# A change to a kernel

A Trainium2 kernel in raw Bass. Each change is traced through the code before it is run; then its result is given, and at the end why.

## The inputs

From the reference program:

~~~python
kernel_name = 'mk_gnn_resnorm_d4_gnn_r32_247f32'
~~~

The reference program's inputs, by name, type and shape:

~~~text
x: float32 [3125, 256]
src: int32 [50000]
dst: int32 [50000]
edge_type_3: int32 [50000]
node_type_4: int32 [3125]
L0_gnn_Wl0: float32 [256, 128]
L0_gnn_Wr0: float32 [256, 128]
L0_gnn_att0: float32 [2, 64]
L0_gnn_b0: float32 [128]
L0_gnn_Wl1: float32 [128, 256]
L0_gnn_Wr1: float32 [128, 256]
L0_gnn_att1: float32 [2, 128]
L0_gnn_b1: float32 [256]
L1_gnn_W: float32 [256, 256]
L1_gnn_attn_l: float32 [1, 8, 32]
L1_gnn_attn_r: float32 [1, 8, 32]
L2_gnn_W_Q: float32 [3, 4, 8, 32, 32]
L2_gnn_W_K: float32 [3, 4, 8, 32, 32]
L2_gnn_W_V: float32 [3, 4, 8, 32, 32]
L2_gnn_W_E: float32 [3, 3, 8, 32, 32]
L2_gnn_mu: float32 [3, 8, 3]
L2_gnn_Wo: float32 [3, 256, 256]
L2_gnn_bo: float32 [3, 256]
L2_gnn_ln1_g: float32 [3, 256]
L2_gnn_ln1_b: float32 [3, 256]
L2_gnn_ln2_g: float32 [3, 256]
L2_gnn_ln2_b: float32 [3, 256]
L2_gnn_w1: float32 [3, 256, 1024]
L2_gnn_b1: float32 [3, 1024]
L2_gnn_w2: float32 [3, 1024, 256]
L2_gnn_b2: float32 [3, 256]
L2_gnn_out_g: float32 [256]
L2_gnn_out_b: float32 [256]
L3_gnn_W1: float32 [256, 1024]
L3_gnn_b1: float32 [1024]
L3_gnn_gamma: float32 [1024]
L3_gnn_beta: float32 [1024]
L3_gnn_W2: float32 [1024, 256]
L3_gnn_b2: float32 [256]
~~~

## The kernel

This version passes the check below. Parts that the changes do not touch are left out, as marked.

~~~python
from contextlib import ExitStack
import concourse.bass as bass
from concourse import mybir
F32 = mybir.dt.float32
I32 = mybir.dt.int32
BF16 = mybir.dt.bfloat16
ALU = mybir.AluOpType
ACT = mybir.ActivationFunctionType
AX = mybir.AxisListType.X
RMAX = bass.bass_isa.ReduceOp.max
P = 128
N, D, E = 3125, 256, 50000
NT = -(-N // P)
NLAST = N - (NT - 1) * P
NP = NT * P
GT = 2
GRP = (E + N + NT * (GT * P - 1)) // (GT * P)
BT = 16
BG = BT // GT
NB = -(-GRP // BG)
T = NB * BT
H = 8
# ... lines 23 to 26 left out
BIG = 2.0 ** 100
PADSEG, PADLOC, PADDST = 9999.0, 999.0, 4000
LH = 64
# ... lines 30 to 32 left out
        self.sem, self.base = handle, 0
    def at(self, n):
        return self.base + n
def ds(start, n):
    return bass.ds(start, n)
def needed(n):
    return not isinstance(n, int) or n > 0
def gnn_kernel(nc, A, out):
    ctx = ExitStack()
    with ctx:
# ... lines 43 to 49 left out
        tab_l2, tab_l3 = dram("tab_l2", (3 * NP, 2 * D)), dram("tab_l3", (NP, D))
        residual = dram("residual", (NP, D))
# ... lines 52 to 55 left out
        ident = sb("ident", [P, P])
# ... lines 57 to 63 left out
        slot_loc = sb("slot_loc", [P, T])
        slot_bar = sb("slot_bar", [P, T])
# ... lines 66 to 69 left out
        type_of = sb("type_of", [P, NT])
        X = sb("X", [P, NT, D])
        acc = sb("acc", [P, NT, 272])
        arena = sb("arena", [P, 24640])
        QTAB = 2 * BT * 512
        qtab = arena[:, QTAB:QTAB + NT * D].rearrange("p (j c) -> p j c", j=NT)
        small = sb("small", [P, 256])
        PS = [ctx.enter_context(nc.psum_tensor(f"bank{i}", [P, 512], F32)) for i in range(8)]
        loaded = sig("loaded")
        step = sig("step")
        made = sig("made")
        converted = sig("converted")
        tick = sig("tick")
        multiplied = sig("multiplied")
# ... lines 84 to 92 left out
                def _(pool):
                    pool.iota(ii, pattern=[[1, P]], base=0, channel_multiplier=0).then_inc(made.sem, 1)
                    pool.iota(pi, pattern=[[1, 1]], base=0, channel_multiplier=1).then_inc(made.sem, 1)
# ... lines 96 to 98 left out
                    def link(op):
                        nonlocal n
                        n += 1
                        op.then_inc(step.sem, 1)
                        dve.wait_ge(step.sem, step.at(n))
# ... lines 104 to 150 left out
        before = arena[:, R0 + 3584:R0 + 4096].bitcast(BF16).rearrange("p (a u c) -> p a u c", a=2, u=QC)
# ... lines 152 to 160 left out
        turned = sig("turned")
        turned_sb = sig("turned_sb")
        paired = sig("paired")
        masked = sig("masked")
# ... lines 165 to 216 left out
                    def link(op):
                        nonlocal n
                        n += 1
                        op.then_inc(step.sem, 1)
                        dve.wait_ge(step.sem, step.at(n))
# ... lines 222 to 268 left out
                    def link(op):
                        nonlocal n
                        n += 1
                        op.then_inc(step.sem, 1)
                        dve.wait_ge(step.sem, step.at(n))
# ... lines 274 to 324 left out
                def _(pool):
                    pool.iota(group_f, pattern=[[1, GRP]], base=0, channel_multiplier=0,
                              allow_small_or_imprecise_dtypes=True).then_inc(made.sem, 1)
# ... lines 328 to 354 left out
        marks = {}
# ... lines 356 to 464 left out
                            def link(op):
                                nonlocal n
                                n += 1
                                op.then_inc(step.sem, 1)
                                dve.wait_ge(step.sem, step.at(5 * x.batch + n))
# ... lines 470 to 608 left out
                def _(pe):
                    pe.wait_ge(loaded.sem, loaded.at(16))
                    for q in range(4):
                        pe.transpose(PS[0][0:q4, q * P:q * P + P], slots[:, q * q4:(q + 1) * q4, 2], ident[:, :])\
                          .then_inc(multiplied.sem, 1)
# ... lines 614 to 638 left out
                def _(pe):
                    pe.wait_ge(loaded.sem, loaded.at(160))
                    for k in range(2):
                        pe.matmul(PS[k][:, 0:T], ones[0:1, :], ends[:, k, :], start=True, stop=True)\
                          .then_inc(multiplied.sem, 1)
# ... lines 644 to 646 left out
                    def link(op):
                        nonlocal n
                        n += 1
                        op.then_inc(step.sem, 1)
                        dve.wait_ge(step.sem, step.at(n))
# ... lines 652 to 687 left out
        TAIL = QTAB + NT * D
# ... lines 689 to 706 left out
        S = {n: sig(n) for n in names}
        arrived = [[sig(f"arrived{a}{k}") for k in range(BG)] for a in range(2)]
        def edge_pass(kind, table, width):
            gin, gatv2, gat, hgt = (kind == k for k in ("gin", "gatv2", "gat", "hgt"))
            cw = {"gatv2": width, "gat": H, "hgt": D, "gin": 0}[kind]
            C = width // H if gatv2 else D // H
# ... lines 713 to 975 left out
                        def link(op):
                            nonlocal linked
                            linked += 1
                            op.then_inc(S["mid"].sem, 1)
                            dve.wait_ge(S["mid"].sem, S["mid"].at(MID * x.batch + linked))
# ... lines 981 to 1117 left out
        hbuf = arena[:, 4096:4096 + NT * D].rearrange("p (j c) -> p j c", j=NT)
        stage = arena[:, 10496:10496 + 2 * 3 * 512].rearrange("p (a c) -> p a c", a=2)
# ... lines 1120 to 1123 left out
        stats = sb("stats", [P, 256])
        ln = sb("ln", [P, 6 * NT])
        flat = "p j c -> p (j c)"
        D_ = {n: sig("d_" + n) for n in ("in", "turned", "turned_sb", "product", "act_out", "dve_out", "tmp",
                                         "hidden", "hidden_sb", "biased", "stats", "normed", "keys", "keys_sb", "typed", "values")}
        stored = [sig("stored0"), sig("stored1")]
# ... lines 1130 to 1145 left out
                def _(sp):
                    with nc.allow_non_contiguous_dma(reason="small weights, once"):
                        for dst, src in pairs[0::2]:
                            sp.dma_start(dst, src).then_inc(loaded.sem, 16)
                    sp.wait_ge(loaded.sem, loaded.at(16 * len(pairs)))
                @block.scalar
                def _(act):
                    with nc.allow_non_contiguous_dma(reason="small weights, once"):
                        for dst, src in pairs[1::2]:
                            act.dma_start(dst, src).then_inc(loaded.sem, 16)
# ... lines 1156 to 1159 left out
                def _(dve):
                    n = 0
                    def link(op):
                        nonlocal n
                        n += 1
                        op.then_inc(step.sem, 1)
                        dve.wait_ge(step.sem, step.at(n))
                    f(dve, link)
                    marks["step"] = n
# ... lines 1169 to 1172 left out
                def _(act):
                    for out_, in_, func in calls:
                        act.activation(out_, in_, func).then_inc(straight.sem, 1)
# ... lines 1176 to 1182 left out
        def layer_norm(gain=None, bias=None, stats_made=False, apply=True):
# ... lines 1184 to 1215 left out
        def project(src, kb, rhs, n, act_out=None, dve_out=None, dve_ops=1, table=None, width=0, bias=None):
# ... lines 1217 to 1224 left out
                            dve.wait_ge(D_["turned"].sem, D_["turned"].at(j - 1))
                        dve.tensor_copy(xin[:, a, 0:kb * P], src(j)).then_inc(D_["in"].sem, 1)
                    def give(j, a):
                        dve.wait_ge(D_["product"].sem, D_["product"].at(j + 1))
                        if act_out:
                            dve.wait_ge(D_["act_out"].sem, D_["act_out"].at(j + 1))
# ... lines 1231 to 1238 left out
                        dve.wait_ge(D_["dve_out"].sem, D_["dve_out"].at(j + 1))
                        block_stats(dve, j).then_inc(D_["stats"].sem, 1)
# ... lines 1241 to 1244 left out
                        dve.wait_ge(D_["stats"].sem, D_["stats"].at(NT))
                @block.tensor
                def _(pe):
                    def turn(j, a):
                        pe.wait_ge(D_["in"].sem, D_["in"].at(j + 1))
                        if needed(j - 1):
                            pe.wait_ge(D_["turned_sb"].sem, D_["turned_sb"].at(j - 1))
                        for k in range(kb):
                            op = pe.transpose(turned[a][:, k * P:k * P + P], xin[:, a, k * P:k * P + P], ident[:, :])
                        op.then_inc(D_["turned"].sem, 1)
                    def multiply(j, a):
                        pe.wait_ge(D_["turned_sb"].sem, D_["turned_sb"].at(j + 1))
                        if act_out:
                            if needed(j - 1):
                                pe.wait_ge(D_["act_out"].sem, D_["act_out"].at(j - 1))
                        if dve_out:
                            if needed(dve_ops * (j - 1)):
                                pe.wait_ge(D_["dve_out"].sem, D_["dve_out"].at(dve_ops * (j - 1)))
# ... lines 1263 to 1265 left out
                        op.then_inc(D_["product"].sem, 1)
# ... lines 1267 to 1269 left out
                    def turn(j, a):
                        act.wait_ge(D_["turned"].sem, D_["turned"].at(j + 1))
                        if needed(j - 1):
                            act.wait_ge(D_["product"].sem, D_["product"].at(j - 1))
                        act.activation(xT[:, a, 0:kb * P], turned[a], ACT.Copy).then_inc(D_["turned_sb"].sem, 1)
                    def give(j, a):
                        act.wait_ge(D_["product"].sem, D_["product"].at(j + 1))
                        if table is not None:
                            wait_stored(act, j, a)
                        act_out(act, j, a, prod[a]).then_inc(D_["act_out"].sem, 1)
# ... lines 1280 to 1285 left out
                                sp.wait_ge(D_["act_out"].sem, D_["act_out"].at(j + 1))
# ... lines 1287 to 1289 left out
                                    sp.wait_ge(D_["dve_out"].sem, D_["dve_out"].at(dve_ops * (j + 1)))
# ... lines 1291 to 1320 left out
        def layer_0():
# ... lines 1322 to 1331 left out
                    .then_inc(D_["dve_out"].sem, 1), table=tab_l0a, width=128)
            edge_pass("gatv2", tab_l0a, 128)
            def denominator(C):
                def f(dve, link, av, inv):
                    link(dve.tensor_scalar(inv, av[:, :, :, C], 1e-30, None, ALU.max))
                    link(dve.reciprocal(inv, inv))
                return f
# ... lines 1339 to 1346 left out
            project(lambda j: hbuf[:, j, 0:128], 1, w[:, :, 256:768], 512,
                    act_out=lambda act, j, a, ps: act.activation(stage[:, a, 0:256], ps[:, 0:256], ACT.Copy),
                    dve_out=lambda dve, j, a, ps: dve.tensor_copy(qtab[:, j, :], ps[:, 256:512])
                    .then_inc(D_["dve_out"].sem, 1), table=tab_l0b, width=256)
            edge_pass("gatv2", tab_l0b, 256)
            def close(dve, link):
                normalised(33, 32, denominator(32))(dve, link)
                link(dve.tensor_tensor(hbuf[:, :, :], hbuf[:, :, :], over_blocks(vecs[:, 256:512]), ALU.add))
                link(dve.tensor_tensor(X[:, :, :], X[:, :, :], hbuf[:, :, :], ALU.add))
            vector_phase(close)
            layer_norm()
        def layer_1():
# ... lines 1359 to 1363 left out
            with nc.Block() as block:
                @block.tensor
                def _(pe):
                    for k in range(2):
                        for o in range(2):
                            pe.transpose(PS[0][:, k * D + o * P:k * D + o * P + P], w_in[:, o, k * P:k * P + P],
                                         ident[:, :]).then_inc(multiplied.sem, 1)
                @block.vector
                def _(dve):
                    dve.wait_ge(multiplied.sem, multiplied.at(4))
                    dve.tensor_copy(w, PS[0][:, :].rearrange("p (k n) -> p k n", k=2)).then_inc(step.sem, 1)
            multiplied.base += 4
            step.base += 1
            def logit_parts(dve, j, a, ps):
                for k, out_ in ((0, stage[:, a, D:D + H]), (1, qtab[:, j, 0:H])):
                    if needed(2 * j + k):
                        dve.wait_ge(D_["dve_out"].sem, D_["dve_out"].at(2 * j + k))
                    dve.tensor_tensor(tmp[:, 0, :], ps, att[:, k * D:k * D + D], ALU.mult).then_inc(D_["tmp"].sem, 1)
                    if needed(2 * j + k + 1):
                        dve.wait_ge(D_["tmp"].sem, D_["tmp"].at(2 * j + k + 1))
                    dve.tensor_reduce(out_, tmp[:, 0, :].rearrange("p (h c) -> p h c", h=H), AX, ALU.add)\
                       .then_inc(D_["dve_out"].sem, 1)
            project(lambda j: X[:, j, :], 2, w, 256,
                    act_out=lambda act, j, a, ps: act.activation(stage[:, a, 0:256], ps, ACT.Copy),
                    dve_out=logit_parts, dve_ops=2, table=tab_l1, width=D + H)
            D_["tmp"].base += 2 * NT
            edge_pass("gat", tab_l1, D + H)
            av = acc[:, :, 0:H * 34].rearrange("p j (h c) -> p j h c", h=H)
# ... lines 1392 to 1394 left out
            def maxima(dve, link):
                link(dve.tensor_copy(top, av[:, :, :, 33]))
                link(dve.tensor_scalar(small[:, 8:9], small[:, 0:1], float(NLAST), -BIG, ALU.is_ge, ALU.mult))
                link(dve.tensor_scalar(top[:, NT - 1, :], top[:, NT - 1, :], small[:, 8:9], None, ALU.add))
                link(dve.tensor_reduce(peak, top.rearrange("p j h -> p h j"), AX, ALU.max))
            vector_phase(maxima)
            with nc.Block() as block:
                @block.gpsimd
                def _(pool):
                    pool.partition_all_reduce(peaks, peak, P, RMAX).then_inc(made.sem, 1)
            made.base += 1
            vector_phase(lambda dve, link: link(dve.tensor_tensor(
                top, top, peaks.unsqueeze(1).to_broadcast([P, NT, H]), ALU.subtract)))
            scalar_phase((factor, top, ACT.Exp))
            def denominator(dve, link, av, inv):
                link(dve.tensor_tensor(inv, av[:, :, :, 32], factor, ALU.mult))
# ... lines 1411 to 1563 stand in the diff
                                        "kinds_sb", "closed", "varied", "rooted", "out_scaled",
                                        "out_made", "blended", "end_scaled", "half_masked")}
        got = {n: sig("got_" + n) for n in ("attention", "ups", "downs", "types", "out")}
        NPAIR = (NT + 1) // 2
        minus_half = arena[:, TAIL + 96:TAIL + 98]
        def blocks_in(s):
            return min(2, NT - 2 * s)
        def norm_parts(kind):
            at = TAIL + 24 * kind
            return (arena[:, at:at + 12].rearrange("p (b f) -> p b f", b=2),
# ... lines 1574 to 1579 stand in the diff
            w2 = arena[:, 2048:4096].rearrange("p (m n) -> p m n", m=8)
            wo = arena[:, 4096:4608].rearrange("p (k n) -> p k n", k=2)
            hid = arena[:, 4608:6656].rearrange("p (m n) -> p m n", m=8)
            head = arena[:, 6656:7168].rearrange("p (b c) -> p b c", b=2)
            headT = arena[:, 7168:7680].rearrange("p (k n) -> p k n", k=2)
            xT = arena[:, 7680:8192].rearrange("p (k n) -> p k n", k=2)
            w_all = arena[:, 8192:9472].rearrange("p (h c) -> p h c", h=H)
            w_k = arena[:, 9472:9728]
            w_kT = arena[:, 9728:9984].rearrange("p (k n) -> p k n", k=2)
            w_e = arena[:, 9984:10752].rearrange("p (k a n) -> p k a n", k=2, a=3)
            sent_rows = arena[:, 10752:12800].rearrange("p (b c) -> p b c", b=2)
            kept_in = arena[:, 8192:8192 + NT * D].rearrange("p (j c) -> p j c", j=NT)
            masked_x = flat_oh[:, 0:2048].rearrange("p (b h t d) -> p b h t d", b=2, h=H, t=4)
            turned_x = flat_oh[:, 2048:4096].rearrange("p (b h n) -> p b h n", b=2, h=H)
            out_gain, out_bias = arena[:, TAIL + 128:TAIL + 128 + D], arena[:, TAIL + 384:TAIL + 384 + D]
            is_type = arena[:, TAIL + 640:TAIL + 640 + 4 * NT].rearrange("p (t j) -> p t j", t=4)
            inv = stats[:, 0:NT * H].rearrange("p (j h) -> p j h", j=NT)
            av = acc[:, :, 0:H * 33].rearrange("p j (h c) -> p j h c", h=H)
            mu = small[:, 32:56].rearrange("p (h t) -> p t h", t=3)
            bo, gain_1, bias_1, b2 = [vecs[:, D * i:D * i + D] for i in range(4)]
            gain_2, bias_2 = att[:, 0:D], att[:, D:2 * D]
            heads = ((0, 3), (3, 6), (6, 8))
            turn_bank = (5, 3, 4, 5)
            def rows_of(s):
                return X[:, 2 * s:2 * s + blocks_in(s), :]
            def as_pair(v, s):
                return v.unsqueeze(1).to_broadcast([P, blocks_in(s), D])
            def typed_part(r):
                h0, h1 = heads[r % 3]
                return h0, h1, PS[6 + r % 2][:, 0:160 * (h1 - h0)].rearrange("p (h c) -> p h c", c=160)
            with nc.Block() as block:
                @block.sync
                def _(sp):
                    with nc.allow_non_contiguous_dma(reason="small weights, once"):
                        sp.dma_start(wo, A["L2_gnn_Wo"][l].rearrange("(k p) n -> p k n", p=P)).then_inc(got["attention"].sem, 16)
                        sp.dma_start(bo, row(A["L2_gnn_bo"][l])).then_inc(got["attention"].sem, 16)
                        sp.dma_start(gain_1, row(A["L2_gnn_ln1_g"][l])).then_inc(got["attention"].sem, 16)
                        sp.dma_start(bias_1, row(A["L2_gnn_ln1_b"][l])).then_inc(got["attention"].sem, 16)
                        sp.dma_start(cols[:, 0:8], A["L2_gnn_b1"][l].rearrange("(m p) -> p m", p=P)).then_inc(got["ups"].sem, 16)
                        sp.dma_start(w1, A["L2_gnn_w1"][l].rearrange("(k p) n -> p k n", p=P)).then_inc(got["ups"].sem, 16)
# ... lines 1620 to 1627 left out
                        else:
# ... lines 1629 to 1631 left out
                                  .then_inc(got["types"].sem, 16)
                                sp.dma_start(w_all[q, :, 32:64], A["L2_gnn_W_V"][l + 1, t].rearrange("h d e -> d h e"))\
                                  .then_inc(got["types"].sem, 16)
                                sp.dma_start(w_k[q, :].rearrange("p (h e) -> p h e", h=H),
                                             A["L2_gnn_W_K"][l + 1, t].rearrange("h d e -> d h e")).then_inc(got["types"].sem, 16)
                            sp.wait_ge(M["kinds"].sem, M["kinds"].at(1))
# ... lines 1638 to 1641 left out
                                      .then_inc(got["types"].sem, 16)
                            mu_ap = A["L2_gnn_mu"]
                            sp.dma_start(small[:, 32:56], bass.AP(tensor=mu_ap.tensor, offset=(l + 1) * H * 3,
                                                                  ap=[[0, P], [1, 3 * H]])).then_inc(got["types"].sem, 16)
                    for s in range(NPAIR):
# ... lines 1647 to 1651 left out
                        for b in range(blocks_in(s)):
                            sp.wait_ge(M["typed_act"].sem, M["typed_act"].at(3 * s + 2 + b))
                            sp.wait_ge(M["typed_dve"].sem, M["typed_dve"].at(3 * s + 1 + 2 * b))
                            j = 2 * s + b
                            rows = tab_l2[:, :].rearrange("(t n) c -> n t c", t=3)[P * j:P * j + P, :, :]
# ... lines 1657 to 1688 left out
                        pe.wait_ge(M["normed"].sem, M["normed"].at(s + 1))
# ... lines 1690 to 1700 left out
                            pe.wait_ge(M["type_sb"].sem, M["type_sb"].at(4 * (s - 1)))
# ... lines 1702 to 1722 left out
                        pe.wait_ge(M["masked"].sem, M["masked"].at(s + 1))
# ... lines 1724 to 1727 left out
                                    pe.wait_ge(M["type_sb"].sem, M["type_sb"].at(4 * s))
# ... lines 1729 to 1731 left out
                                    pe.wait_ge(M["type_sb"].sem, M["type_sb"].at(4 * s + 1))
# ... lines 1733 to 1735 left out
                                op.then_inc(M["type_turned"].sem, 1)
                    def transform(s):
                        if s == 0:
                            pe.wait_ge(M["kinds_sb"].sem, M["kinds_sb"].at(6))
                        for b in range(blocks_in(s)):
                            pe.wait_ge(M["type_sb"].sem, M["type_sb"].at(4 * s + 2 * b + 2))
# ... lines 1742 to 1749 left out
                                op.then_inc(M["typed"].sem, 1)
# ... lines 1751 to 1755 left out
                            pe.wait_ge(M["keys_sb"].sem, M["keys_sb"].at(1))
                            for k in range(2):
                                pe.matmul(PS[6 + k][:, 0:384], w_kT[:, k, :], w_e[:, k, :, :].rearrange("p a n -> p (a n)"),
                                          start=True, stop=True).then_inc(M["keys"].sem, 1)
# ... lines 1760 to 1775 left out
                            pe.wait_ge(got["types"].sem, got["types"].at(16 * 21))
# ... lines 1777 to 1853 left out
                    def root(kind):
                        nonlocal i
                        i += 1
                        _, _, rs, _, va = norm_parts(kind)
                        pool.wait_ge(M["varied"].sem, M["varied"].at(i))
                        pool.tensor_tensor(rs, va, minus_half, ALU.pow).then_inc(M["rooted"].sem, 1)
# ... lines 1860 to 1884 left out
                def _(dve):
                    n = 0
                    def link(op):
                        nonlocal n
                        n += 1
                        op.then_inc(step.sem, 1)
                        dve.wait_ge(step.sem, step.at(n))
# ... lines 1892 to 1986 left out
                    for s in range(NPAIR + 2):
# ... lines 1988 to 2007 left out
                        if s == 1 and not last:
                            dve.wait_ge(M["keys"].sem, M["keys"].at(1))
                            link(dve.tensor_scalar(small[:, 32:56], small[:, 32:56], float(32.0 ** -0.5), None, ALU.mult))
                            dve.tensor_copy(w_kT, PS[6][:, 0:2 * P].rearrange("p (k n) -> p k n", k=2))\
                               .then_inc(M["keys_sb"].sem, 1)
# ... lines 2013 to 2022 left out
            if last:
# ... lines 2024 to 2027 left out
                stored[0].base += 16 * NPAIR
                return
            got["types"].base += 16 * 21
            M["masked"].base += NPAIR
            M["type_turned"].base += 2 * NT
            M["type_sb"].base += 2 * NT
            M["typed"].base += 3 * NT
            M["typed_act"].base += 3 * (NPAIR - 1) + 2
            M["typed_dve"].base += 3 * (NPAIR - 1) + 1
            M["keys"].base += 3
            M["keys_sb"].base += 1
            M["kinds"].base += 1
            M["kinds_sb"].base += 6
# ... lines 2041 to 2053 stand in the diff
            self_loops(-1)
        def layer_3():
            w1 = flat_oh[:, 0:2048].rearrange("p (k n) -> p k n", k=2)
            w2 = flat_oh[:, 2048:4096].rearrange("p (m n) -> p m n", m=8)
            edge_pass("gin", tab_l3, D)
            load((w1, A["L3_gnn_W1"].rearrange("(k p) n -> p k n", p=P)),
                 (w2, A["L3_gnn_W2"].rearrange("(m p) n -> p m n", p=P)),
                 (vecs[:, 0:D], row(A["L3_gnn_b2"])),
                 (cols[:, 0:8], A["L3_gnn_b1"].rearrange("(m p) -> p m", p=P)),
                 (cols[:, 8:16], A["L3_gnn_gamma"].rearrange("(m p) -> p m", p=P)),
                 (cols[:, 16:24], A["L3_gnn_beta"].rearrange("(m p) -> p m", p=P)))
            hid = [arena[:, NP * m:NP * m + NP] for m in range(7)] + [border[:, 0:NP]]
            turned = [PS[0][:, 0:D], PS[7][:, 0:D]]
            hp = [[PS[1], PS[2]], [PS[3], PS[4]]]
            rows_in = vecs[:, D:3 * D].rearrange("p (a c) -> p a c", a=2)
            with nc.Block() as block:
                @block.vector
                def _(dve):
                    def take(j, a):
                        if needed(j - 1):
                            dve.wait_ge(D_["turned"].sem, D_["turned"].at(j - 1))
                        dve.tensor_copy(rows_in[:, a, :], acc[:, j, 0:D]).then_inc(D_["in"].sem, 1)
                    sweep(dve, take)
                @block.tensor
                def _(pe):
                    def turn(j, a):
                        pe.wait_ge(D_["in"].sem, D_["in"].at(j + 1))
                        if needed(j - 1):
                            pe.wait_ge(D_["turned_sb"].sem, D_["turned_sb"].at(j - 1))
# ... lines 2083 to 2085 left out
                        op.then_inc(D_["turned"].sem, 1)
                    def ups(j, a):
                        pe.wait_ge(D_["turned_sb"].sem, D_["turned_sb"].at(j + 1))
# ... lines 2089 to 2097 left out
                def _(act):
                    def turn(j, a):
                        act.wait_ge(D_["turned"].sem, D_["turned"].at(j + 1))
                        if needed(8 * (j - 1)):
                            act.wait_ge(D_["hidden"].sem, D_["hidden"].at(8 * (j - 1)))
                        act.activation(spreads[:, a, :], turned[a], ACT.Copy).then_inc(D_["turned_sb"].sem, 1)
# ... lines 2104 to 2117 left out
            mv = acc[:, 2, 0:16].rearrange("p (m f) -> p m f", f=2)
# ... lines 2119 to 2188 left out
def kernel(**inputs):
# ... lines 2190 to 2194 left out
    A = {name: nc.dram_tensor(name, a.shape, mybir.dt.from_np(a.dtype), kind="ExternalInput").ap()
# ... lines 2196 to 2200 left out
~~~

## The check

Each version is built for the chip and then run in the instruction-level simulator with its race detector on. The run must end, and the outputs must be finite and agree with the reference within bounds. A version can fail by a data race, a semaphore race, a deadlock, NaN or inf, wrong values, a read of memory that it has not written, or a refusal by the build. The simulator fills memory that was never written with NaN and refuses most reads of bytes that still belong to an earlier tile.

## Change 1, to the kernel above

~~~diff
--- before.py
+++ after.py
@@ -1411,153 +1411,10 @@
                 link(dve.tensor_scalar(inv, inv, 1e-6, None, ALU.max))
                 link(dve.reciprocal(inv, inv))
                 link(dve.tensor_tensor(inv, inv, factor, ALU.mult))
-            def close(dve, link):
-                normalised(34, 32, denominator)(dve, link)
-                link(dve.tensor_tensor(X[:, :, :], X[:, :, :], hbuf[:, :, :], ALU.add))
-            vector_phase(close)
-            layer_norm()
+            def invert(dve, link):
+                denominator(dve, link, av, stats[:, 0:NT * H].rearrange("p (j h) -> p j h", j=NT))
+            vector_phase(invert)
         flat_oh = onehots[:, :, :, :].rearrange("p a t c -> p (a t c)")
-        def typed_tables(l):
-            w_all = arena[:, 0:1280].rearrange("p (h c) -> p h c", h=H)
-            w_k = arena[:, 1280:1536]
-            w_kT = arena[:, 1536:1792].rearrange("p (k n) -> p k n", k=2)
-            w_e = arena[:, 1792:2560].rearrange("p (k a n) -> p k a n", k=2, a=3)
-            mu = small[:, 32:56].rearrange("p (h t) -> p t h", t=3)
-            masked_x = flat_oh[:, 0:2048].rearrange("p (a h t d) -> p a h t d", a=2, h=H, t=4)
-            turned_x = flat_oh[:, 2048:4096].rearrange("p (a h n) -> p a h n", a=2, h=H)
-            is_type = stats[:, 0:4 * NT].rearrange("p (t j) -> p t j", t=4)
-            parts = [stage[:, a, 0:4 * D].rearrange("p (s h e) -> p h s e", s=4, h=H) for a in range(2)]
-            def prepare(dve, link):
-                link(dve.memset(arena[:, 1792:2560], 0.0))
-                for t in range(4):
-                    link(dve.tensor_scalar(is_type[:, t, :], type_of[:, :], float(t), None, ALU.is_equal))
-            vector_phase(prepare)
-            pairs = []
-            for t in range(4):
-                q = slice(32 * t, 32 * t + 32)
-                pairs += [(w_all[q, :, 0:32], A["L2_gnn_W_Q"][l, t].rearrange("h d e -> d h e")),
-                          (w_all[q, :, 32:64], A["L2_gnn_W_V"][l, t].rearrange("h d e -> d h e")),
-                          (w_k[q, :].rearrange("p (h e) -> p h e", h=H), A["L2_gnn_W_K"][l, t].rearrange("h d e -> d h e"))]
-            for hh in range(4):
-                q = slice(32 * hh, 32 * hh + 32)
-                for k in range(2):
-                    pairs.append((w_e[q, k, :, q], A["L2_gnn_W_E"][l, :, 4 * k + hh].rearrange("a d e -> d a e")))
-            mu_ap = A["L2_gnn_mu"]
-            pairs.append((small[:, 32:56], bass.AP(tensor=mu_ap.tensor, offset=l * H * 3, ap=[[0, P], [1, 3 * H]])))
-            load(*pairs)
-            with nc.Block() as block:
-                @block.tensor
-                def _(pe):
-                    for k in range(2):
-                        pe.transpose(PS[0][:, k * P:k * P + P], w_k[:, k * P:k * P + P], ident[:, :])\
-                          .then_inc(multiplied.sem, 1)
-                    pe.wait_ge(step.sem, step.at(2))
-                    for k in range(2):
-                        pe.matmul(PS[2 + k][:, 0:384], w_kT[:, k, :], w_e[:, k, :, :].rearrange("p a n -> p (a n)"),
-                                  start=True, stop=True).then_inc(multiplied.sem, 1)
-                @block.vector
-                def _(dve):
-                    dve.tensor_scalar(small[:, 32:56], small[:, 32:56], float(32.0 ** -0.5), None, ALU.mult)\
-                       .then_inc(step.sem, 1)
-                    dve.wait_ge(multiplied.sem, multiplied.at(2))
-                    dve.tensor_copy(w_kT, PS[0][:, 0:2 * P].rearrange("p (k n) -> p k n", k=2)).then_inc(step.sem, 1)
-                    dve.wait_ge(step.sem, step.at(1))
-                    dve.wait_ge(multiplied.sem, multiplied.at(4))
-                    for k in range(2):
-                        for t in range(3):
-                            dve.tensor_tensor(w_all[:, 4 * k:4 * k + 4, 64 + 32 * t:96 + 32 * t],
-                                              PS[2 + k][:, t * P:t * P + P].rearrange("p (h e) -> p h e", h=4),
-                                              mu[:, t, 4 * k:4 * k + 4].unsqueeze(2).to_broadcast([P, 4, 32]), ALU.mult)\
-                               .then_inc(step.sem, 1)
-            multiplied.base += 4
-            step.base += 8
-            heads = ((0, 3), (3, 6), (6, 8))
-            prod = [[PS[2 + 3 * a + b][:, 0:160 * (h1 - h0)].rearrange("p (h c) -> p h c", c=160)
-                     for b, (h0, h1) in enumerate(heads)] for a in range(2)]
-            def wait_both_stored(eng, j, a):
-                if needed(16 * (j - a)):
-                    eng.wait_ge(stored[a].sem, stored[a].at(16 * (j - a)))
-            with nc.Block() as block:
-                @block.vector
-                def _(dve):
-                    def mask(j, a):
-                        if needed(j - 1):
-                            dve.wait_ge(D_["turned"].sem, D_["turned"].at(j - 1))
-                        for t in range(4):
-                            op = dve.tensor_scalar(masked_x[:, a, :, t, :], X[:, j, :].rearrange("p (h d) -> p h d", h=H),
-                                                   stats[:, ds(t * NT + j, 1)], None, ALU.mult)
-                        op.then_inc(D_["in"].sem, 1)
-                    def give(j, a):
-                        dve.wait_ge(D_["product"].sem, D_["product"].at(j + 1))
-                        wait_both_stored(dve, j, a)
-                        for b in (1, 2):
-                            h0, h1 = heads[b]
-                            dve.tensor_copy(qtab[:, j, 32 * h0:32 * h1].rearrange("p (h e) -> p h e", e=32),
-                                            prod[a][b][:, :, 0:32])
-                            op = dve.tensor_copy(parts[a][:, h0:h1, :, :],
-                                                 prod[a][b][:, :, 32:160].rearrange("p h (s e) -> p h s e", s=4))
-                        op.then_inc(D_["dve_out"].sem, 1)
-                    sweep(dve, mask, None, give)
-                @block.tensor
-                def _(pe):
-                    def turn(j, a):
-                        pe.wait_ge(D_["in"].sem, D_["in"].at(j + 1))
-                        if needed(2 * j):
-                            pe.wait_ge(D_["turned_sb"].sem, D_["turned_sb"].at(2 * j))
-                        for h in range(H):
-                            op = pe.transpose(PS[h // 4][:, h % 4 * P:h % 4 * P + P],
-                                              masked_x[:, a, h, :, :].rearrange("p t d -> p (t d)"), ident[:, :])
-                        op.then_inc(D_["turned"].sem, 1)
-                    def transform(j, a):
-                        pe.wait_ge(D_["turned_sb"].sem, D_["turned_sb"].at(2 * j + 2))
-                        if needed(j - 1):
-                            pe.wait_ge(D_["dve_out"].sem, D_["dve_out"].at(j - 1))
-                            pe.wait_ge(D_["act_out"].sem, D_["act_out"].at(j - 1))
-                        for b, (h0, h1) in enumerate(heads):
-                            for h in range(h0, h1):
-                                op = pe.matmul(prod[a][b][:, h - h0, :], turned_x[:, a, h, :], w_all[:, h, :],
-                                               start=True, stop=True)
-                        op.then_inc(D_["product"].sem, 1)
-                    sweep(pe, turn, transform)
-                @block.scalar
-                def _(act):
-                    def turn(j, a):
-                        act.wait_ge(D_["turned"].sem, D_["turned"].at(j + 1))
-                        if needed(j - 1):
-                            act.wait_ge(D_["product"].sem, D_["product"].at(j - 1))
-                        for k in range(2):
-                            act.activation(turned_x[:, a, 4 * k:4 * k + 4, :].rearrange("p h n -> p (h n)"), PS[k][:, :],
-                                           ACT.Copy).then_inc(D_["turned_sb"].sem, 1)
-                    def give(j, a):
-                        act.wait_ge(D_["product"].sem, D_["product"].at(j + 1))
-                        wait_both_stored(act, j, a)
-                        act.activation(qtab[:, j, 0:96].rearrange("p (h e) -> p h e", e=32), prod[a][0][:, :, 0:32], ACT.Copy)
-                        act.activation(parts[a][:, 0:3, :, :],
-                                       prod[a][0][:, :, 32:160].rearrange("p h (s e) -> p h s e", s=4), ACT.Copy)\
-                           .then_inc(D_["act_out"].sem, 1)
-                    sweep(act, turn, None, give)
-                @block.sync
-                def _(sp):
-                    def store(j, a):
-                        sp.wait_ge(D_["act_out"].sem, D_["act_out"].at(j + 1))
-                        sp.sem_inc(tick.sem, 1)
-                        sp.wait_ge(D_["dve_out"].sem, D_["dve_out"].at(j + 1))
-                        sp.sem_inc(tick.sem, 1)
-                        rows = tab_l2[:, :].rearrange("(t n) c -> n t c", t=3)[ds(P * j, P), :, :]
-                        sp.dma_start(rows[:, :, 0:D], stage[:, a, D:4 * D].rearrange("p (t c) -> p t c", t=3))\
-                          .then_inc(stored[a].sem, 16)
-                        sp.dma_start(rows[:, :, D:2 * D], stage[:, a, 0:D].unsqueeze(1).to_broadcast([P, 3, D]))\
-                          .then_inc(stored[a].sem, 16)
-                    sweep(sp, store)
-                    for a in range(2):
-                        if needed(32 * ((NT + 1 - a) // 2)):
-                            sp.wait_ge(stored[a].sem, stored[a].at(32 * ((NT + 1 - a) // 2)))
-                            sp.sem_inc(tick.sem, 1)
-            for n_ in ("in", "turned", "product", "dve_out", "act_out"):
-                D_[n_].base += NT
-            D_["turned_sb"].base += 2 * NT
-            for a in range(2):
-                stored[a].base += 32 * ((NT + 1 - a) // 2)
         M = {n: sig("m_" + n) for n in ("head_made", "head_turned", "head_sb", "mixed", "attended", "normed", "x_turned",
                                         "x_sb", "hidden", "hidden_sb", "fed", "fed_sum", "masked", "type_turned",
                                         "type_sb", "typed", "typed_act", "typed_dve", "keys", "keys_sb", "kinds",
@@ -1574,6 +1431,226 @@
                     arena[:, at + 12:at + 16].rearrange("p (b f) -> p b f", b=2),
                     arena[:, at + 16:at + 18], arena[:, at + 18:at + 20], arena[:, at + 20:at + 22])
         FIRST, SECOND, OUT, END = range(4)
+        def first_tables(lanes):
+            head = arena[:, 6656:7168].rearrange("p (b c) -> p b c", b=2)
+            w_all = arena[:, 8192:9472].rearrange("p (h c) -> p h c", h=H)
+            w_k = arena[:, 9472:9728]
+            w_kT = arena[:, 9728:9984].rearrange("p (k n) -> p k n", k=2)
+            w_e = arena[:, 9984:10752].rearrange("p (k a n) -> p k a n", k=2, a=3)
+            sent_rows = arena[:, 10752:12800].rearrange("p (b c) -> p b c", b=2)
+            masked_x = flat_oh[:, 0:2048].rearrange("p (b h t d) -> p b h t d", b=2, h=H, t=4)
+            turned_x = flat_oh[:, 2048:4096].rearrange("p (b h n) -> p b h n", b=2, h=H)
+            is_type = arena[:, TAIL + 640:TAIL + 640 + 4 * NT].rearrange("p (t j) -> p t j", t=4)
+            inv = stats[:, 0:NT * H].rearrange("p (j h) -> p j h", j=NT)
+            av = acc[:, :, 0:H * lanes].rearrange("p j (h c) -> p j h c", h=H)
+            mu = small[:, 32:56].rearrange("p (h t) -> p t h", t=3)
+            heads = ((0, 3), (3, 6), (6, 8))
+            turn_bank = (5, 3, 4, 1)
+            def rows_of(s):
+                return X[:, 2 * s:2 * s + blocks_in(s), :]
+            def typed_part(r):
+                h0, h1 = heads[r % 3]
+                return h0, h1, PS[6 + r % 2][:, 0:160 * (h1 - h0)].rearrange("p (h c) -> p h c", c=160)
+            def mask(eng, s, types):
+                eng.wait_ge(M["normed"].sem, M["normed"].at(s + 1))
+                if s > 0:
+                    eng.wait_ge(M["type_turned"].sem, M["type_turned"].at(4 * s))
+                for b in range(blocks_in(s)):
+                    j = 2 * s + b
+                    for t in types:
+                        op = eng.tensor_scalar(masked_x[:, b, :, t, :], X[:, j, :].rearrange("p (h d) -> p h d", h=H),
+                                               is_type[:, t, j:j + 1], None, ALU.mult)
+                return op
+            with nc.Block() as block:
+                @block.sync
+                def _(sp):
+                    with nc.allow_non_contiguous_dma(reason="small weights, once"):
+                        for t in range(4):
+                            q = slice(32 * t, 32 * t + 32)
+                            sp.dma_start(w_k[q, :].rearrange("p (h e) -> p h e", h=H),
+                                         A["L2_gnn_W_K"][0, t].rearrange("h d e -> d h e")).then_inc(got["types"].sem, 16)
+                            sp.dma_start(w_all[q, :, 0:32], A["L2_gnn_W_Q"][0, t].rearrange("h d e -> d h e"))\
+                              .then_inc(got["types"].sem, 16)
+                            sp.dma_start(w_all[q, :, 32:64], A["L2_gnn_W_V"][0, t].rearrange("h d e -> d h e"))\
+                              .then_inc(got["types"].sem, 16)
+                        sp.wait_ge(M["kinds"].sem, M["kinds"].at(1))
+                        for hh in range(4):
+                            q = slice(32 * hh, 32 * hh + 32)
+                            for k in range(2):
+                                sp.dma_start(w_e[q, k, :, q], A["L2_gnn_W_E"][0, :, 4 * k + hh].rearrange("a d e -> d a e"))\
+                                  .then_inc(got["types"].sem, 16)
+                        mu_ap = A["L2_gnn_mu"]
+                        sp.dma_start(small[:, 32:56], bass.AP(tensor=mu_ap.tensor, offset=0, ap=[[0, P], [1, 3 * H]]))\
+                          .then_inc(got["types"].sem, 16)
+                    for s in range(NPAIR):
+                        sp.wait_ge(M["normed"].sem, M["normed"].at(s + 1))
+                        sp.dma_start(residual[2 * s * P:(2 * s + blocks_in(s)) * P, :].rearrange("(j p) c -> p j c", p=P),
+                                     rows_of(s)).then_inc(loaded.sem, 16)
+                        for b in range(blocks_in(s)):
+                            sp.wait_ge(M["typed_act"].sem, M["typed_act"].at(3 * s + 2 + b))
+                            sp.wait_ge(M["typed_dve"].sem, M["typed_dve"].at(3 * s + 1 + 2 * b))
+                            j = 2 * s + b
+                            rows = tab_l2[:, :].rearrange("(t n) c -> n t c", t=3)[P * j:P * j + P, :, :]
+                            sp.dma_start(rows[:, :, 0:D], sent_rows[:, b, D:4 * D].rearrange("p (t c) -> p t c", t=3))\
+                              .then_inc(stored[b].sem, 16)
+                            sp.dma_start(rows[:, :, D:2 * D], sent_rows[:, b, 0:D].unsqueeze(1).to_broadcast([P, 3, D]))\
+                              .then_inc(stored[b].sem, 16)
+                    for b in range(2):
+                        sp.wait_ge(stored[b].sem, stored[b].at(32 * ((NT + 1 - b) // 2)))
+                    sp.wait_ge(loaded.sem, loaded.at(16 * NPAIR))
+                @block.tensor
+                def _(pe):
+                    pe.wait_ge(got["types"].sem, got["types"].at(16 * 21))
+                    for k in range(2):
+                        op = pe.transpose(PS[6][:, k * P:k * P + P], w_k[:, k * P:k * P + P], ident[:, :])
+                    op.then_inc(M["keys"].sem, 1)
+                    pe.wait_ge(M["keys_sb"].sem, M["keys_sb"].at(1))
+                    for k in range(2):
+                        pe.matmul(PS[6 + k][:, 0:384], w_kT[:, k, :], w_e[:, k, :, :].rearrange("p a n -> p (a n)"),
+                                  start=True, stop=True).then_inc(M["keys"].sem, 1)
+                    for s in range(NPAIR):
+                        pe.wait_ge(M["masked"].sem, M["masked"].at(s + 1))
+                        pe.wait_ge(M["half_masked"].sem, M["half_masked"].at(s + 1))
+                        for u in range(2 * blocks_in(s)):
+                            if s > 0:
+                                pe.wait_ge(M["type_sb"].sem, M["type_sb"].at(4 * (s - 1) + u + 1))
+                            for h in range(4 * (u % 2), 4 * (u % 2) + 4):
+                                op = pe.transpose(PS[turn_bank[u]][:, h % 4 * P:h % 4 * P + P],
+                                                  masked_x[:, u // 2, h, :, :].rearrange("p t d -> p (t d)"), ident[:, :])
+                            op.then_inc(M["type_turned"].sem, 1)
+                        if s == 0:
+                            pe.wait_ge(M["kinds_sb"].sem, M["kinds_sb"].at(6))
+                        for b in range(blocks_in(s)):
+                            pe.wait_ge(M["type_sb"].sem, M["type_sb"].at(4 * s + 2 * b + 2))
+                            for r in range(3 * b, 3 * b + 3):
+                                done = M["typed_dve"] if r % 2 else M["typed_act"]
+                                if 3 * s + r // 2 > 0:
+                                    pe.wait_ge(done.sem, done.at(3 * s + r // 2))
+                                h0, h1, ps = typed_part(r)
+                                for h in range(h0, h1):
+                                    op = pe.matmul(ps[:, h - h0, :], turned_x[:, b, h, :], w_all[:, h, :],
+                                                   start=True, stop=True)
+                                op.then_inc(M["typed"].sem, 1)
+                @block.scalar
+                def _(act):
+                    def scale_rows(s):
+                        _, _, rs, nm, _ = norm_parts(FIRST)
+                        act.wait_ge(M["out_scaled"].sem, M["out_scaled"].at(s + 1))
+                        for b in range(blocks_in(s)):
+                            op = act.activation(X[:, 2 * s + b, :], X[:, 2 * s + b, :], ACT.Identity,
+                                                scale=rs[:, b:b + 1], bias=nm[:, b:b + 1])
+                        op.then_inc(M["normed"].sem, 1)
+                    scale_rows(0)
+                    for s in range(NPAIR):
+                        if s + 1 < NPAIR:
+                            scale_rows(s + 1)
+                        for u in range(2 * blocks_in(s)):
+                            act.wait_ge(M["type_turned"].sem, M["type_turned"].at(4 * s + u + 1))
+                            if s > 0:
+                                act.wait_ge(M["typed"].sem, M["typed"].at(6 * (s - 1) + 3 * (u // 2) + 3))
+                            act.activation(turned_x[:, u // 2, 4 * (u % 2):4 * (u % 2) + 4, :].rearrange("p h n -> p (h n)"),
+                                           PS[turn_bank[u]][:, :], ACT.Copy).then_inc(M["type_sb"].sem, 1)
+                        for r in range(0, 3 * blocks_in(s), 2):
+                            j, b = 2 * s + r // 3, r // 3
+                            act.wait_ge(M["typed"].sem, M["typed"].at(6 * s + r + 1))
+                            if s > 0:
+                                act.wait_ge(stored[b].sem, stored[b].at(32 * s))
+                            h0, h1, ps = typed_part(r)
+                            act.activation(qtab[:, j, 32 * h0:32 * h1].rearrange("p (h e) -> p h e", e=32), ps[:, :, 0:32],
+                                           ACT.Copy)
+                            act.activation(sent_rows[:, b, :].rearrange("p (s h e) -> p h s e", s=4, h=H)[:, h0:h1, :, :],
+                                           ps[:, :, 32:160].rearrange("p h (s e) -> p h s e", s=4), ACT.Copy)\
+                               .then_inc(M["typed_act"].sem, 1)
+                @block.gpsimd
+                def _(pool):
+                    def root(i):
+                        _, _, rs, _, va = norm_parts(FIRST)
+                        pool.wait_ge(M["varied"].sem, M["varied"].at(i + 1))
+                        pool.tensor_tensor(rs, va, minus_half, ALU.pow).then_inc(M["rooted"].sem, 1)
+                    root(0)
+                    for s in range(NPAIR):
+                        if s + 1 < NPAIR:
+                            root(s + 1)
+                        mask(pool, s, (3,)).then_inc(M["half_masked"].sem, 1)
+                @block.vector
+                def _(dve):
+                    n = 0
+                    def link(op):
+                        nonlocal n
+                        n += 1
+                        op.then_inc(step.sem, 1)
+                        dve.wait_ge(step.sem, step.at(n))
+                    def prepare(s):
+                        st, mv, rs, nm, va = norm_parts(FIRST)
+                        k = blocks_in(s)
+                        link(dve.tensor_tensor(head[:, 0:k, :].rearrange("p b (h c) -> p b h c", h=H),
+                                               av[:, 2 * s:2 * s + k, :, 0:32],
+                                               inv[:, 2 * s:2 * s + k, :].unsqueeze(3).to_broadcast([P, k, H, 32]), ALU.mult))
+                        link(dve.tensor_tensor(rows_of(s), rows_of(s), head[:, 0:k, :], ALU.add))
+                        for b in range(k):
+                            op = dve.bn_stats(out=st[:, b, :], in_=X[:, 2 * s + b, :])
+                        link(op)
+                        for b in range(k):
+                            op = dve.bn_aggr(out=mv[:, b, :], in_=st[:, b, :])
+                        link(op)
+                        dve.tensor_scalar(va, mv[:, :, 1], 1e-5, None, ALU.add).then_inc(M["varied"].sem, 1)
+                        if s > 0:
+                            dve.wait_ge(M["normed"].sem, M["normed"].at(s))
+                        dve.wait_ge(M["rooted"].sem, M["rooted"].at(s + 1))
+                        dve.scalar_tensor_tensor(nm, mv[:, :, 0], -1.0, rs, ALU.mult, ALU.mult)\
+                           .then_inc(M["out_scaled"].sem, 1)
+                    dve.memset(w_e, 0.0).then_inc(M["kinds"].sem, 1)
+                    link(dve.memset(minus_half, -0.5))
+                    for t in range(4):
+                        op = dve.tensor_scalar(is_type[:, t, :], type_of[:, :], float(t), None, ALU.is_equal)
+                    link(op)
+                    dve.sem_inc(M["kinds"].sem, 1)
+                    prepare(0)
+                    link(dve.scalar_tensor_tensor(slot_loc[:, :], slot_bar[:, :], -PADLOC / BIG, slot_loc[:, :],
+                                                  ALU.mult, ALU.add))
+                    dve.wait_ge(M["keys"].sem, M["keys"].at(1))
+                    link(dve.tensor_scalar(small[:, 32:56], small[:, 32:56], float(32.0 ** -0.5), None, ALU.mult))
+                    dve.tensor_copy(w_kT, PS[6][:, 0:2 * P].rearrange("p (k n) -> p k n", k=2))\
+                       .then_inc(M["keys_sb"].sem, 1)
+                    for s in range(NPAIR):
+                        if s + 1 < NPAIR:
+                            prepare(s + 1)
+                        mask(dve, s, (0, 1, 2)).then_inc(M["masked"].sem, 1)
+                        if s == 0:
+                            dve.wait_ge(M["keys"].sem, M["keys"].at(3))
+                            for k in range(2):
+                                for t in range(3):
+                                    dve.tensor_tensor(w_all[:, 4 * k:4 * k + 4, 64 + 32 * t:96 + 32 * t],
+                                                      PS[6 + k][:, t * P:t * P + P].rearrange("p (h e) -> p h e", h=4),
+                                                      mu[:, t, 4 * k:4 * k + 4].unsqueeze(2).to_broadcast([P, 4, 32]), ALU.mult)\
+                                       .then_inc(M["kinds_sb"].sem, 1)
+                        for r in range(1, 3 * blocks_in(s), 2):
+                            j, b = 2 * s + r // 3, r // 3
+                            dve.wait_ge(M["typed"].sem, M["typed"].at(6 * s + r + 1))
+                            if s > 0:
+                                dve.wait_ge(stored[b].sem, stored[b].at(32 * s))
+                            h0, h1, ps = typed_part(r)
+                            dve.tensor_copy(qtab[:, j, 32 * h0:32 * h1].rearrange("p (h e) -> p h e", e=32), ps[:, :, 0:32])
+                            dve.tensor_copy(sent_rows[:, b, :].rearrange("p (s h e) -> p h s e", s=4, h=H)[:, h0:h1, :, :],
+                                            ps[:, :, 32:160].rearrange("p h (s e) -> p h s e", s=4))\
+                               .then_inc(M["typed_dve"].sem, 1)
+                    marks["step"] = n
+            step.base += marks["step"]
+            loaded.base += 16 * NPAIR
+            for n_ in ("out_scaled", "normed", "varied", "rooted", "masked", "half_masked"):
+                M[n_].base += NPAIR
+            got["types"].base += 16 * 21
+            for n_ in ("type_turned", "type_sb"):
+                M[n_].base += 2 * NT
+            M["typed"].base += 3 * NT
+            M["typed_act"].base += 3 * (NPAIR - 1) + 2
+            M["typed_dve"].base += 3 * (NPAIR - 1) + 1
+            M["keys"].base += 3
+            M["keys_sb"].base += 1
+            M["kinds"].base += 2
+            M["kinds_sb"].base += 6
+            for b in range(2):
+                stored[b].base += 32 * ((NT + 1 - b) // 2)
         def dense_sweep(l):
             last = l == 2
             w1 = arena[:, 0:2048].rearrange("p (k n) -> p k n", k=2)
@@ -2041,13 +2118,10 @@
             for b in range(2):
                 stored[b].base += 32 * ((NT + 1 - b) // 2)
         def layer_2():
-            blocks = lambda t: t[:, :].rearrange("(j p) c -> p j c", p=P)
-            load((blocks(residual), X[:, :, :]))
             def self_loops(sign):
                 vector_phase(lambda dve, link: link(dve.scalar_tensor_tensor(
                     slot_loc[:, :], slot_bar[:, :], -sign * PADLOC / BIG, slot_loc[:, :], ALU.mult, ALU.add)))
-            self_loops(1)
-            typed_tables(0)
+            first_tables(34)
             for l in range(3):
                 edge_pass("hgt", tab_l2, 2 * D)
                 dense_sweep(l)
~~~

### Trace

1. The diff, hunk by hunk.
   - Hunk 1, `layer_1` tail: `close` (divide, add into X) and `layer_norm()` go. `invert` now writes the reciprocal denominators to `stats[:, 0:200]`.
   - Hunk 1, `typed_tables`: removed (banks 0 to 7, `D_` semaphores, `stage`).
   - Hunk 2: adds `first_tables(lanes)`, which uses arena, `stats`, X, `flat_oh`, `qtab`, `slot_loc`, banks 1 and 3 to 7, the `M` semaphores, `got["types"]`, `stored`, `loaded` and `step`.
   - Hunk 3, `layer_2`: drops the residual store and `self_loops(1)`, and calls `first_tables(34)`.

2. Sizes. NT = 25, NLAST = 53, NPAIR = 13, and `blocks_in(12)` = 1. QTAB = 16384 and TAIL = 16384 + 6400 = 22784, so `is_type` ends at 23524, inside 24640. `sent_rows` ends at 12800, below QTAB. `acc` with 34 lanes is 8·34 = 272, its full width. The norm, `is_type` and `minus_half` ranges are disjoint: FIRST takes TAIL+0..22, `minus_half` TAIL+96..98, `is_type` from TAIL+640.

3. Does `inv` survive? `invert` writes `stats[:, 0:200]`, and `prepare` reads it in a later block. The lines that place `factor` and `top` are left out, so aliasing with `stats` cannot be decided here. Nothing printed shows it.

4. Weights. SP issues 12 DMAs, waits `kinds` ≥ 1, then issues 8 + 1, for 21 in all. PE waits 16·21, which matches. `dve.memset(w_e, 0.0).then_inc(M["kinds"].sem, 1)` precedes the `w_e` DMAs. The second, `dve.sem_inc(M["kinds"].sem, 1)`, comes after a `link` on a later VectorE operation. The Trainium skill gives VectorE a strict FIFO queue, so the wait for 1 is met by the memset. The base grows by 2, which agrees.

5. Keys. PE transposes into bank 6; VectorE waits `keys` 1, scales `mu` (under `link`), and copies `w_kT` with `keys_sb`. PE then multiplies into banks 6 and 7, and VectorE waits `keys` 3 and makes six products (`kinds_sb` 6) before PE's first typed matmul. `w_all` columns 64 to 159 are complete by then, and banks 6 and 7 are free.

6. Transposes. For s > 0, unit u waits `type_sb` 4(s−1)+u+1, the evacuation of that same bank among 5, 3, 4, 1. With four different banks each unit is covered. The last pair gives 48 + 2 = 50 = 2·NT. `masked_x` is rewritten only after `type_turned` 4s. Pool writes t = 3 and VectorE t = 0 to 2, and PE waits for both semaphores.

7. Typed rounds. Even r uses bank 6 and ScalarE; odd r uses bank 7 and VectorE. Before round r of pair s, the earlier count on that engine is 3s + r//2, exactly the wait. Finals are 39 − 1 = 38 = 3·12 + 2 for ScalarE and 37 for VectorE, matching the bases. SP waits 3s+2+b and 3s+1+2b: for s = 0, b = 1 this is 3 and 3, which covers rounds 3, 4 and 5. `sent_rows` reuse waits `stored[b]` 32s, with two 16s per pair. The final totals are 13·32 and 12·32.

8. Residual and X. ScalarE scales X in place, then `normed`, then SP stores. SP waits `loaded` 16·13 at the end. Pool's and VectorE's masks read X and `is_type` after `normed`, which chains back through `out_scaled` to the `is_type` link. `self_loops(1)` reappears as the `-PADLOC / BIG` operation, with the same sign.

9. The norm scratch is single-buffered: one `rs`, one `nm`, one `va` per kind. Its writers and readers are:
   - VectorE writes `va` and increments `varied`;
   - Pool waits `varied` i+1, reads `va` and writes `rs`;
   - VectorE waits `normed` s, then `rooted` s+1, then reads `rs`, writes `nm` and increments `out_scaled`;
   - ScalarE waits `out_scaled` s+1 and reads `rs` and `nm` in `scale_rows(s)`.

   For `nm` the wait `M["normed"].at(s)` stands before the write, so its reuse closes. For `va`, VectorE has waited `rooted` before the next write.

10. Question: what holds Pool's write of `rs` for pair s+1 until ScalarE has read `rs` for pair s? In `prepare`, `.then_inc(M["varied"].sem, 1)` stands ahead of the `normed` wait. `root` waits only `pool.wait_ge(M["varied"].sem, M["varied"].at(i + 1))`, so that `normed` wait does not cover `rs`.

11. A middle trip, s = 5. `prepare(6)` raises `varied` to 7 and Pool writes `rs`. Before it, in trip 4, VectorE waited for `typed` of pair 4. Those matmuls waited for `type_sb` of pair 4, and ScalarE issues `scale_rows(5)` before those copies. Its FIFO queue thus puts the reads of pair 5's `rs` before pair 6's root. The indirect chain closes this for every s ≥ 1.

12. The first trip, pair 0 to pair 1. VectorE runs `prepare(0)` (`out_scaled` = 1), the `slot_loc` link, the `keys` 1 wait, the `mu` link and the `w_kT` copy, then `prepare(1)`, which raises `varied` to 2. No typed round has run. The `keys` wait comes from PE, which waited only for DMAs that depended on `kinds`, so no path passes through ScalarE. Pool has executed only `root(0)`; in trip 0 it calls `root(s + 1)` before `mask(pool, s, (3,))`, so its first `normed` wait comes after the write.

13. So ScalarE's two activations in `scale_rows(0)`, `scale=rs[:, b:b + 1]`, and Pool's `pool.tensor_tensor(rs, va, minus_half, ALU.pow)` of `root(1)` touch the same two columns with no order between them. The weight DMAs and the key path probably delay `prepare(1)` well past these reads, so the values may come out right. That delay is timing, not a semaphore.

14. Deadlock: `prepare(s+1)` needs `normed` s+1, which ScalarE gives from `out_scaled` s+1, already raised. ScalarE's `scale_rows(s+1)` itself waits only for `prepare(s+1)` and, through it, Pool's root, both placed ahead of pair s's masks, and only work of earlier pairs stands before it in ScalarE's queue. No cycle appears.

15. Weighing. Counts, banks and table reuse hold. The unordered pair is `root(1)`'s write of `rs` against `scale_rows(0)`'s reads, present on every schedule as a missing order. The forecast is a report from the race detector on those `rs` bytes; the residual doubt is whether the detector judges by order or by overlap in time.

Verdict before the run: it fails with a data race (chance of passing: 17 in 100).

### Result

The version failed with a data race.

~~~text
RaceCondition: Single-core race (core 0)
WRITE(arena) without proper synchronization with prior op READ(arena) which is Activation instruction #5258, but this WRITE is only synchronized with Activation instructions through #5257.
Prior Instruction I-26026 : ACT Activation wait:S[m_out_scaled]>=1 out=[dt.float32@X_set:[[6400, 128], [1, 256]]] in=[dt.float32@X_set:[[6400, 128], [1, 256]], dt.float32@arena_set+22802:[[24640, 128], [1, 1]], dt.float32@arena_set+22800:[[24640, 128], [1, 1]], 0] func=ActivationFunctionType.Identity 
Current Instruction I-26363 :  PL TensorTensor wait:S[m_varied]>=2 out=[dt.float32@arena_set+22800:[[24640, 128], [1, 2]]] in=[dt.float32@arena_set+22804:[[24640, 128], [1, 2]], dt.float32@arena_set+22880:[[24640, 128], [1, 2]]] op=AluOpType.pow  update:S[m_rooted]++1
~~~

## Trying a fix

Step 13 found this fault. The message's write I-26363 waits `varied` >= 2, so it is `root(1)`, writing `rs` at 22800 (TAIL + 16); I-26026, Activation #5258, reads that for block 0. `prepare` must wait for `normed` before raising `varied`.

~~~diff
--- before.py
+++ after.py
@@ -1594,7 +1594,7 @@
                             op = dve.bn_aggr(out=mv[:, b, :], in_=st[:, b, :])
                         link(op)
-                        dve.tensor_scalar(va, mv[:, :, 1], 1e-5, None, ALU.add).then_inc(M["varied"].sem, 1)
                         if s > 0:
                             dve.wait_ge(M["normed"].sem, M["normed"].at(s))
+                        dve.tensor_scalar(va, mv[:, :, 1], 1e-5, None, ALU.add).then_inc(M["varied"].sem, 1)
                         dve.wait_ge(M["rooted"].sem, M["rooted"].at(s + 1))
                         dve.scalar_tensor_tensor(nm, mv[:, :, 0], -1.0, rs, ALU.mult, ALU.mult)\
~~~

`root(s)` now follows `varied` s+1, which follows `normed` s, so both scaling activations of pair s−1 have read `rs`; `nm` stays covered. No count or base changes. ScalarE needs only `out_scaled` s for that `normed`, raised by `prepare(s-1)`, so no cycle arises. The remaining risk is a second fault hidden by the early stop, such as `stats` overlapping `factor` in left-out lines. Passing is likely. Chance of passing: 85 in 100.

The patched version passed the check.

The run confirms that order before `varied` suffices in the simulator; the patched version was not run on a chip. It cures the fault: with one `rs` this order is needed. Only `root(1)` gains an order against the previous pair's scaling; by step 11 the later roots already had it. "ScalarE needs only `out_scaled` s" in the try is too narrow: from s = 3 on, `scale_rows(s-1)` also stands in ScalarE's queue behind its copies of earlier pairs. The conclusion holds, since for every s from 2 on VectorE has already waited for `typed` of pair s−2, which ScalarE's scaling of pair s−1 precedes. "must wait for `normed`" in the cause is too strong: a wait in Pool's `root`, before its write, would also order the pair.

## Why change 1 failed

The deciding rule is in the Trainium skill: engines run in parallel and order only through semaphores. Before the change `layer_norm()` ended `layer_1`, ahead of the tables; its body is left out.

The missing order is real on a chip. Whether it does damage there is not run: the key path and the linked operations likely delay `root(1)` past those reads.

The trace in hindsight. Step 12 decided it, with steps 9 and 10 naming the lines; step 11 correctly confined the gap to the first trip. One clause of step 12 is too broad: of the 21 DMAs that PE waited for, only the nine issued after SP's `kinds` wait depend on it. The conclusion stands, since none passes through ScalarE.

The result settles step 15's doubt: the detector judged by order, as "only synchronized with" shows. Step 3 left `factor` and `top` open; the patched version leaves that code alone and passed.

To carry over. When a software-pipelined loop calls the next trip's preparation early on one shared scratch, check the first trip separately: each engine that rewrites the scratch needs a wait reaching any previous reader on another engine before its own write, its own or one carried by the signal it waits for, and a wait placed after that signal does not count.
